# A change to a kernel

A Trainium2 kernel in raw Bass. Each change is traced through the code before it is run; then its result is given, and at the end why.

## The inputs

From the reference program:

~~~python
kernel_name = 'mk_hybrid_d1_jaxref_r8_64bb93'
~~~

The reference program's inputs, by name, type and shape:

~~~text
L0_attn_a_x: float32 [8, 512, 128]
L0_attn_a_Wq: float32 [128, 128]
L0_attn_a_Wk: float32 [128, 128]
L0_attn_a_Wv: float32 [128, 128]
L0_attn_a_Wb: float32 [16, 128]
L0_attn_a_Wo: float32 [128, 128]
L0_attn_a_conv_q: float32 [128, 4]
L0_attn_a_conv_k: float32 [128, 4]
L0_attn_a_conv_v: float32 [128, 4]
L0_attn_a_o_norm_w: float32 [8]
L0_attn_b_Wq: float32 [128, 128]
L0_attn_b_Wk: float32 [128, 128]
L0_attn_b_Wv: float32 [128, 128]
L0_attn_b_Wo: float32 [128, 128]
L0_attn_b_bo: float32 [128]
L0_ffn_Wg: float32 [128, 8]
L0_ffn_W1: float32 [8, 128, 256]
L0_ffn_W2: float32 [8, 256, 128]
~~~

## The kernel

This version passes the check below. Parts that the changes do not touch are left out, as marked.

~~~python
from contextlib import ExitStack
import concourse.bass as bass
from concourse import mybir
F32 = mybir.dt.float32
ALU = mybir.AluOpType
ACT = mybir.ActivationFunctionType
AX_X = mybir.AxisListType.X
B, L, D = 8, 512, 128
H, HD = 16, 8
KC = 4
E, FF = 8, 256
CH = 64
NCH = L // CH
NT = B * CH
J = NT // 128
NB = CH // 2
FC = FF // 128
HV = HD + 1
NP = H // 2
LN_EPS, DELTA_EPS, LIN_EPS = 1e-5, 1e-6, 1e-5
QSCALE = float(HD) ** -0.5
def due(count):
    return not isinstance(count, int) or count > 0
def held(eng, count):
    return count if isinstance(count, int) else eng.snap(eng.to_reg(count))
def bc(ap, axis, n):
    ap = ap.unsqueeze(axis)
    shape = list(ap.shape)
    shape[axis] = n
    return ap.to_broadcast(shape)
def build(nc, d, out):
    with ExitStack() as ctx:
        def sb(name, shape):
            return ctx.enter_context(nc.sbuf_tensor(name, shape, F32))
        def sem(name):
            return ctx.enter_context(nc.semaphore(name))
        ident = sb("ident", [128, 128])
# ... lines 38 to 40 left out
        state_mask = sb("state_mask", [128, H, HV])
        head_mask = sb("head_mask", [128, HD])
        wqkv = sb("wqkv", [128, 3, D])
        conv = sb("conv", [128, 3, KC, D])
        wtap = sb("wtap", [128, 3, KC, D])
        wbeta = sb("wbeta", [128, H])
        wo_a = sb("wo_a", [128, D])
# ... lines 48 to 56 left out
        w2 = sb("w2", [128, E, FC, D])
        eps_ln = sb("eps_ln", [128, 1])
        eps_on = sb("eps_on", [128, 1])
        one_col = sb("one_col", [128, 1])
        x_in = sb("x_in", [128, J, D])
        bn6 = sb("bn6", [128, J, 6])
        mv = sb("mv", [128, J, 2])
# ... lines 64 to 68 left out
        beta_T = sb("beta_T", [H, NT])
        sq = sb("sq", [128, 2, NT])
        rqk = sb("rqk", [128, 2, NT])
        pin = sb("pin", [128, 3, HD, CH])
        beta_p = sb("beta_p", [128, CH])
        q_p = sb("q_p", [128, HD, CH])
        k_p = sb("k_p", [128, HD, CH])
        nkb = sb("nkb", [128, HD, CH])
        prod_mem = sb("prod_mem", [128, CH * HD * HV])
        prod = prod_mem[:].rearrange("p (t m e) -> p t m e", t=CH, m=HD)
        u = sb("u", [128, NB, 2, HD])
        hist_mem = sb("hist_mem", [128, (NB + 1) * HD * HD * 3])
        hist = hist_mem[:].rearrange("p (n m d s) -> p n m d s", n=NB + 1, m=HD, d=HD)
        dots = sb("dots", [128, 2, NB, HD])
        ng = sb("ng", [128, NB])
        nqk = sb("nqk", [128, NB])
        oq_mem = sb("oq_mem", [128, NB * HD * HD])
        oq = oq_mem[:].rearrange("p (n m d) -> p n m d", n=NB, m=HD)
        ofix = sb("ofix", [128, NB, HD])
        o_p = sb("o_p", [128, HD, CH])
        o_T = sb("o_T", [128, NT])
        osq = sb("osq", [128, NT])
# ... lines 91 to 132 left out
        x3 = oq_mem[:, 2 * NT:3 * NT].rearrange("p (j d) -> p j d", j=J)
        bank = ctx.enter_context(nc.psum_tensor("bank", [128, 8, 512], F32))
        TB, QB, KB, MB, XB, ZB, YB = 0, 1, 2, 3, 4, 5, 7
        s_qkv = nc.dram_tensor("s_qkv", [3, B, D, CH], F32, kind="Internal").ap()
        s_beta = nc.dram_tensor("s_beta", [B, H, CH], F32, kind="Internal").ap()
        s_o = nc.dram_tensor("s_o", [B, H, HD, CH], F32, kind="Internal").ap()
        s_x = nc.dram_tensor("s_x", [NCH, 128, J * D], F32, kind="Internal").ap()
        go, w_loaded, taps_ready = sem("go"), sem("w_loaded"), sem("taps_ready")
        pool_ready = sem("pool_ready")
# ... lines 142 to 146 left out
        beta_ready, silu_ready = sem("beta_ready"), sem("silu_ready")
        squared, norms, norm_max = sem("squared"), sem("norms"), sem("norm_max")
        norm_log, norm_ready, qk_ready = sem("norm_log"), sem("norm_ready"), sem("qk_ready")
        qkv_stored, pairs_loaded = sem("qkv_stored"), sem("pairs_loaded")
        pairs_taken, dot_ready = sem("pairs_taken"), sem("dot_ready")
        scal_ready, step, o_part = sem("scal_ready"), sem("step"), sem("o_part")
        o_ready, o_stored, o_loaded = sem("o_ready"), sem("o_stored"), sem("o_loaded")
        o_squared, o_norms, o_log = sem("o_squared"), sem("o_norms"), sem("o_log")
        o_rnorm, on_ready, o_projected = sem("o_rnorm"), sem("on_ready"), sem("o_projected")
        xr_loaded = sem("xr_loaded")
# ... lines 157 to 172 left out
        lin_transposed, linT_ready, lin_projected = sem("lin_transposed"), sem("linT_ready"), sem("lin_projected")
        x3_ready = sem("x3_ready")
        psum_inv = sem("psum_inv")
        WEIGHTS = [(ident, d["ident"]), (wqkv, d["wqkv"]), (conv, d["conv"]), (wbeta, d["wbeta"]),
                   (ones_block, d["ones_block"]), (wo_a, d["wo_a"]), (onorm, d["onorm"]), (wg, d["wg"]),
                   (lower, d["lower"]), (w1, d["w1"]), (w2, d["w2"]), (causal, d["causal"]),
                   (state_mask, d["state_mask"]), (head_mask, d["head_mask"]), (wqk_b, d["wqk_b"]),
                   (wv_b, d["wv_b"]), (wo_b, d["wo_b"]), (bo_row, d["bo_row"])]
        ALL_W = 16 * len(WEIGHTS)
        block = ctx.enter_context(nc.Block())
        @block.sync
        def _(sp):
            def load_x(c):
                taken = held(sp, J * c)
                sp.wait_ge(go, 1)
                if due(taken):
                    sp.wait_ge(xn_ready, taken)
                sp.dma_start(x_in[:].rearrange("p j d -> p (j d)"), d["x"][c]).then_inc(x_loaded, 16)
            def pairs(c):
                one, two, three = held(sp, c + 1), held(sp, 2 * (c + 1)), held(sp, 3 * (c + 1))
                read, stored, taken = held(sp, 16 * 4 * c), held(sp, 16 * 4 * (c + 1)), held(sp, 5 * c)
                sp.wait_ge(go, 1)
                sp.wait_ge(qk_ready, two)
                sp.wait_ge(silu_ready, three)
                sp.wait_ge(beta_ready, one)
                if due(read):
                    sp.wait_ge(pairs_loaded, read)
                for z in range(3):
                    sp.dma_start(s_qkv[z].rearrange("b p t -> p b t"),
                                 qkv[:, z, :].rearrange("p (b t) -> p b t", b=B)).then_inc(qkv_stored, 16)
                sp.dma_start(s_beta.rearrange("b h t -> h b t"),
                             beta_T[:].rearrange("h (b t) -> h b t", b=B)).then_inc(qkv_stored, 16)
                sp.wait_ge(go, 1)
                sp.wait_ge(qkv_stored, stored)
                if due(taken):
                    sp.wait_ge(pairs_taken, taken)
                for z in range(3):
                    sp.dma_start(pin[:, z].rearrange("p d t -> p (d t)"),
                                 s_qkv[z].rearrange("b (h d) t -> (b h) (d t)", h=H)).then_inc(pairs_loaded, 16)
                sp.dma_start(beta_p[:], s_beta.rearrange("b h t -> (b h) t")).then_inc(pairs_loaded, 16)
            def heads_out(c):
                last, this, stored = held(sp, c), held(sp, c + 1), held(sp, 16 * (c + 1))
                sp.wait_ge(go, 1)
                sp.wait_ge(o_ready, this)
                sp.dma_start(s_o.rearrange("b h m t -> (b h) (m t)"),
                             o_p[:].rearrange("p m t -> p (m t)")).then_inc(o_stored, 16)
                sp.wait_ge(go, 1)
                if due(last):
                    sp.wait_ge(x1_ready, last)
                sp.dma_start(x_r[:].rearrange("p j d -> p (j d)"), d["x"][c]).then_inc(xr_loaded, 16)
                sp.wait_ge(go, 1)
                sp.wait_ge(o_stored, stored)
                if due(last):
                    sp.wait_ge(on_ready, last)
                sp.dma_start(o_T[:].rearrange("p (b t) -> p b t", b=B),
                             s_o.rearrange("b h m t -> (h m) b t")).then_inc(o_loaded, 16)
            def store_mid(c):
                this = held(sp, c + 1)
                sp.wait_ge(go, 1)
                sp.wait_ge(x2_ready, this)
                sp.dma_start(s_x[c], x2[:].rearrange("p j d -> p (j d)")).then_inc(x2_stored, 16)
            def load_mid(c):
                last, stored = held(sp, c), held(sp, 16 * (c + 1))
                sp.wait_ge(go, 1)
                sp.wait_ge(x2_stored, stored)
                if due(last):
                    sp.wait_ge(x3_ready, last)
                sp.dma_start(x_b[:].rearrange("p j d -> p (j d)"), s_x[c]).then_inc(xb_loaded, 16)
# ... lines 241 to 246 left out
            for dst, src in WEIGHTS:
                sp.dma_start(dst[:], src).then_inc(w_loaded, 16)
            load_x(1)
            pairs(0)
            load_x(2)
            pairs(1)
            heads_out(0)
            load_x(3)
            pairs(2)
            store_mid(0)
            with sp.Fori(2, NCH - 2) as i:
                heads_out(i - 1)
                load_x(i + 2)
                pairs(i + 1)
                store_mid(i - 1)
            heads_out(NCH - 3)
            pairs(NCH - 1)
            store_mid(NCH - 3)
            heads_out(NCH - 2)
            store_mid(NCH - 2)
            heads_out(NCH - 1)
            store_mid(NCH - 1)
            load_mid(0)
            load_mid(1)
# ... lines 271 to 277 left out
        def _(pool):
            nc.gpsimd.memset(one_col[:], 1.0).then_inc(go, 1)
            nc.gpsimd.memset(xnT[:, :, 0:KC - 1], 0.0).then_inc(pool_ready, 1)
            nc.gpsimd.memset(eps_ln[:], LN_EPS).then_inc(pool_ready, 1)
            nc.gpsimd.memset(eps_on[:], DELTA_EPS).then_inc(pool_ready, 1)
            nc.gpsimd.memset(ones_row[:], 1.0).then_inc(pool_ready, 1)
            nc.gpsimd.memset(state[:].rearrange("p b h e -> p (b h e)"), 0.0).then_inc(pool_ready, 1)
            nc.gpsimd.memset(v_bd[:].rearrange("p b n r e -> p (b n r e)"), 0.0).then_inc(pool_ready, 1)
            pool.wait_ge(pool_ready, 6)
            for par in range(2):
                nc.gpsimd.memset(v_bd[64 * par:64 * par + 64, :, :, par, HD], 1.0).then_inc(pool_ready, 1)
        POOL_ALL = 8
        @block.scalar
        def _(act):
            def prep_rstd(c):
                act.wait_ge(mv_ready, J * (c + 1))
                nc.scalar.activation(rstd[:], mv[:, :, 1], ACT.Ln, bias=eps_ln[:]).then_inc(rstd_log, 1)
                act.wait_ge(rstd_log, c + 1)
                nc.scalar.activation(rstd[:], rstd[:], ACT.Exp, scale=-0.5).then_inc(rstd_ready, 1)
# ... lines 297 to 323 left out
            def prep_square(c):
                act.wait_ge(silu_ready, 3 * c + 2)
                nc.scalar.activation(sq[:], qkv[:, 0:2], ACT.Square).then_inc(squared, 1)
            def prep_norm(c):
                act.wait_ge(norm_max, c + 1)
                nc.scalar.activation(rqk[:], rqk[:], ACT.Ln).then_inc(norm_log, 1)
                act.wait_ge(norm_log, c + 1)
                nc.scalar.activation(rqk[:], rqk[:], ACT.Exp, scale=-0.5).then_inc(norm_ready, 1)
            def out_square(c):
                act.wait_ge(o_loaded, 16 * (c + 1))
                nc.scalar.activation(osq[:], o_T[:], ACT.Square).then_inc(o_squared, 1)
            def out_norm(c):
# ... lines 336 to 374 left out
            def moe_expert(n, e):
                if e + 2 < E:
                    moe_scale(n, e + 2)
                moe_relu(n, e)
                if e + 1 < E:
                    moe_xeT(n, e + 1)
            def moe_end(n):
                act.wait_ge(y_part, E * (n + 1))
                nc.scalar.copy(yT[:], bank[:, YB, :]).then_inc(yT_ready, 1)
            def prep(c, first=False):
                prep_rstd(c)
                prep_xnT(c, first)
                for z in range(3):
                    prep_sigmoid(c, z)
                prep_beta(c)
                prep_square(c)
                prep_norm(c)
            def out_moe(c):
                out_square(c)
                out_norm(c)
                moe_rstd(c)
                moe_xfT(c)
                moe_exp(c)
                moe_start(c)
                for e in range(E):
                    moe_expert(c, e)
                moe_end(c)
            def both(i):
                c, n = i + 1, i - 1
                prep_rstd(c)
                prep_xnT(c)
                out_square(n)
# ... lines 407 to 448 left out
            act.wait_ge(go, 1)
            act.wait_ge(pool_ready, POOL_ALL)
            prep(0, first=True)
            prep(1)
            both(1)
            with act.Fori(2, NCH - 1) as i:
                both(i)
            out_moe(NCH - 2)
            out_moe(NCH - 1)
            def lin_pre(c):
                prep_rstd(NCH + c)
                lin_xT(c)
# ... lines 461 to 501 left out
        def _(pe):
# ... lines 503 to 580 left out
            def moe_expert(n, e):
                moe_up(n, e)
                if e + 1 < E:
                    moe_xe(n, e + 1)
                if e >= 1:
                    moe_down(n, e - 1)
            def moe_end(n):
                moe_down(n, E - 1)
                pe.wait_ge(yT_ready, n + 1)
                for j in range(J):
                    last = nc.tensor.transpose(bank[:, YB, 128 * j:128 * j + 128], yT[:, 128 * j:128 * j + 128], ident[:])
                last.then_inc(y_transposed, 1)
            def prep(c):
                prep_transpose(c)
                for z in range(3):
                    prep_project(c, z)
                prep_beta(c)
                prep_norms(c)
            def out_moe(c):
                out_norms(c)
                out_project(c)
                moe_transpose(c)
                moe_route(c)
                moe_xe(c, 0)
                for e in range(E):
                    moe_expert(c, e)
                moe_end(c)
            def both(i):
                c, n = i + 1, i - 1
                prep_transpose(c)
                out_norms(n)
                prep_project(c, 0)
                out_project(n)
                prep_project(c, 1)
                moe_transpose(n)
                prep_project(c, 2)
                moe_route(n)
                prep_beta(c)
                prep_norms(c)
                moe_xe(n, 0)
                for e in range(E):
                    moe_expert(n, e)
                moe_end(n)
            pe.wait_ge(w_loaded, ALL_W)
            pe.wait_ge(pool_ready, POOL_ALL)
            pe.wait_ge(taps_ready, 2)
            prep(0)
            prep(1)
            both(1)
            with pe.Fori(2, NCH - 1) as i:
                both(i)
            out_moe(NCH - 2)
            out_moe(NCH - 1)
            def lin_project(c):
                pe.wait_ge(xnT_ready, NCH + c + 1)
                if due(3 * c):
# ... lines 637 to 716 left out
            def lin_pre(c):
                prep_transpose(NCH + c)
# ... lines 719 to 775 left out
        def _(dve):
# ... lines 777 to 789 left out
            def prep_stats(c):
                dve.wait_ge(x_loaded, 16 * (c + 1))
                stats(x_in, bn6, mv, bn_done, mv_ready, c)
            def prep_xn(c):
                dve.wait_ge(rstd_ready, c + 1)
                if due(c):
                    dve.wait_ge(xn_transposed, c)
                normed(xn, x_in, mv, rstd, xn_ready)
            def prep_silu(c, z):
                dve.wait_ge(sig_ready, 3 * c + z + 1)
                if z == 0:
                    if due(16 * 4 * c):
                        dve.wait_ge(qkv_stored, 16 * 4 * c)
                tt(qkv[:, z], bank[:, (QB, KB, QB)[z], :], sig[:, z], ALU.mult).then_inc(silu_ready, 1)
            def prep_norm_max(c):
                dve.wait_ge(norms, c + 1)
                ts(rqk[:], bank[:, QB:QB + 2, :], DELTA_EPS ** 2, None, ALU.max).then_inc(norm_max, 1)
            def prep_qk(c):
                dve.wait_ge(norm_ready, c + 1)
                stt(qkv[:, 0], qkv[:, 0], QSCALE, rqk[:, 0], ALU.mult, ALU.mult).then_inc(qk_ready, 1)
                tt(qkv[:, 1], qkv[:, 1], rqk[:, 1], ALU.mult).then_inc(qk_ready, 1)
            def delta_pre(c, first=False):
                dve.wait_ge(pairs_loaded, 16 * 4 * (c + 1))
                nc.vector.tensor_copy(q_p[:], pin[:, 0]).then_inc(pairs_taken, 1)
                nc.vector.tensor_copy(k_p[:], pin[:, 1]).then_inc(pairs_taken, 1)
                stt(nkb[:], pin[:, 1], -1.0, bc(beta_p[:], 1, HD), ALU.mult, ALU.mult).then_inc(pairs_taken, 1)
                tt(prod[:, :, :, HD].rearrange("p t m -> p m t"), pin[:, 2], bc(beta_p[:], 1, HD), ALU.mult
                   ).then_inc(pairs_taken, 1)
                if first:
                    nc.vector.memset(hist[:, 0, :, :, 2], 0.0).then_inc(pairs_taken, 1)
                else:
                    nc.vector.tensor_copy(hist[:, 0, :, :, 2], hist[:, NB, :, :, 2]).then_inc(pairs_taken, 1)
                dve.wait_ge(pairs_taken, 5 * c + 3)
                tt(dots[:, 0], nkb[:, :, 1::2].rearrange("p d n -> p n d"), k_p[:, :, 0::2].rearrange("p d n -> p n d"),
                   ALU.mult).then_inc(dot_ready, 1)
                tt(dots[:, 1], q_p[:, :, 0::2].rearrange("p d n -> p n d"), k_p[:, :, 1::2].rearrange("p d n -> p n d"),
                   ALU.mult).then_inc(dot_ready, 1)
                dve.wait_ge(dot_ready, 2 * c + 1)
                red(ng[:], dots[:, 0], AX_X, ALU.add).then_inc(scal_ready, 1)
                dve.wait_ge(dot_ready, 2 * c + 2)
                red(nqk[:], dots[:, 1], AX_X, ALU.add, negate=True).then_inc(scal_ready, 1)
                dve.wait_ge(pairs_taken, 5 * (c + 1))
                dve.wait_ge(scal_ready, 2 * (c + 1))
            def delta_block(c, n):
                at = 5 * (NB * c + n)
                s_in = hist[:, n, :, :, 2]
                if n:
                    if due(at):
                        dve.wait_ge(step, at)
                t = slice(2 * n, 2 * n + 2)
                tt(prod[:, t, :, 0:HD], bc(s_in, 1, 2), bc(nkb[:, :, t].rearrange("p d t -> p t d"), 2, HD), ALU.mult
                   ).then_inc(step, 1)
                dve.wait_ge(step, at + 1)
                red(u[:, n], prod[:, t], AX_X, ALU.add).then_inc(step, 1)
                dve.wait_ge(step, at + 2)
                stt(u[:, n, 1], u[:, n, 0], ng[:, n:n + 1], u[:, n, 1], ALU.mult, ALU.add).then_inc(step, 1)
                dve.wait_ge(step, at + 3)
                tt(hist[:, n, :, :, 0:2].rearrange("p m d s -> p s m d"), bc(u[:, n], 3, HD),
                   bc(k_p[:, :, t].rearrange("p d t -> p t d"), 2, HD), ALU.mult).then_inc(step, 1)
                dve.wait_ge(step, at + 4)
                red(hist[:, n + 1, :, :, 2], hist[:, n], AX_X, ALU.add).then_inc(step, 1)
            def delta_out(c):
                dve.wait_ge(step, 5 * NB * (c + 1))
                if due(16 * c):
                    dve.wait_ge(o_stored, 16 * c)
                for s in range(2):
                    if s:
                        dve.wait_ge(o_part, 5 * c + 3)
                    tt(oq, hist[:, 1:, :, :, 2], bc(q_p[:, :, s::2].rearrange("p d n -> p n d"), 2, HD), ALU.mult
                       ).then_inc(o_part, 1)
                    if s == 0:
                        tt(ofix[:], u[:, :, 1], bc(nqk[:], 2, HD), ALU.mult).then_inc(o_part, 1)
                    dve.wait_ge(o_part, 5 * c + (1, 4)[s])
                    red(o_p[:, :, s::2].rearrange("p m n -> p n m"), oq, AX_X, ALU.add).then_inc(o_part, 1)
                dve.wait_ge(o_part, 5 * (c + 1))
                o0 = o_p[:, :, 0::2].rearrange("p m n -> p n m")
                tt(o0, o0, ofix[:], ALU.add).then_inc(o_ready, 1)
            def out_on(c):
                dve.wait_ge(o_rnorm, c + 1)
                tt(on[:], o_T[:], orn[:], ALU.mult).then_inc(on_ready, 1)
            def out_residual(c):
                dve.wait_ge(o_projected, c + 1)
                dve.wait_ge(xr_loaded, 16 * (c + 1))
                tt(x1[:], x_r[:], bank[:, MB, :].rearrange("p (j d) -> p j d", j=J), ALU.add).then_inc(x1_ready, 1)
                dve.wait_ge(x1_ready, c + 1)
                stats(x1, bn6f, mvf, bnf_done, mvf_ready, c)
            def moe_xn(n, src):
                dve.wait_ge(rstdf_ready, n + 1)
                if due(E * n):
                    dve.wait_ge(xe_ready, E * n)
                normed(xf, src, mvf, rstdf, xf_ready)
# ... lines 881 to 908 left out
            def moe_residual(n, stored):
                dve.wait_ge(y_transposed, n + 1)
                if due(stored):
                    dve.wait_ge(x2_stored, stored)
                tt(x2[:], x1[:], bank[:, YB, :].rearrange("p (j d) -> p j d", j=J), ALU.add).then_inc(x2_ready, 1)
            dve.wait_ge(w_loaded, ALL_W)
            tt(wtap[:], bc(wqkv[:], 2, KC), conv[:], ALU.mult).then_inc(taps_ready, 1)
            ts(wo_n[:], wo_a[:], onorm[:], None, ALU.mult).then_inc(taps_ready, 1)
            dve.wait_ge(pool_ready, POOL_ALL)
            def prep_all(c):
                prep_stats(c)
                prep_xn(c)
                for z in range(3):
                    prep_silu(c, z)
                prep_norm_max(c)
                prep_qk(c)
            def step1(i, prep=True, moe=True, first=False):
                c, n = i + 1, i - 1
                delta_pre(i, first)
                for blk in range(NB):
                    delta_block(i, blk)
                    if prep:
                        if blk == 0:
                            prep_stats(c)
                        elif blk == 1:
                            prep_xn(c)
                        elif blk in (5, 7, 10):
                            prep_silu(c, (5, 7, 10).index(blk))
                        elif blk == 13:
                            prep_norm_max(c)
                        elif blk == 15:
                            prep_qk(c)
                    if moe:
                        if blk == 4:
                            out_on(n)
                        elif blk == 6:
                            out_residual(n)
                        elif blk == 8:
                            moe_xn(n, x1)
                        elif blk == 11:
                            moe_rank(n)
                        elif blk == 12:
                            moe_gate(n)
                delta_out(i)
                if moe:
                    moe_residual(n, 16 * n)
            prep_all(0)
            step1(0, moe=False, first=True)
            step1(1)
            with dve.Fori(2, NCH - 1) as i:
                step1(i)
            step1(NCH - 1, prep=False)
            n = NCH - 1
            out_on(n)
            out_residual(n)
            moe_xn(n, x1)
            moe_rank(n)
            moe_gate(n)
            moe_residual(n, 16 * n)
            def lin_pre(c):
                dve.wait_ge(xb_loaded, 16 * (c + 1))
                stats(x_b, bn6, mv, bn_done, mv_ready, NCH + c)
# ... lines 971 to 1063 left out
def kernel(**inputs):
# ... lines 1065 to 1075 left out
    arrays = {
# ... lines 1077 to 1081 left out
        "onorm": np.tile(a("attn_a_o_norm_w"), H)[:, None],
# ... lines 1083 to 1098 left out
    d = {k: nc.dram_tensor("in_" + k, v.shape, mybir.dt.from_np(v.dtype), kind="ExternalInput").ap()
         for k, v in arrays.items()}
    out = nc.dram_tensor("out_x", (NCH, 128, J * D), F32, kind="ExternalOutput").ap()
# ... lines 1102 to 1106 left out
~~~

## The check

Each version is built for the chip and then run in the instruction-level simulator with its race detector on. The run must end, and the outputs must be finite and agree with the reference within bounds. A version can fail by a data race, a semaphore race, a deadlock, NaN or inf, wrong values, a read of memory that it has not written, or a refusal by the build. The simulator fills memory that was never written with NaN and refuses most reads of bytes that still belong to an earlier tile.

## Change 1, to the kernel above

~~~diff
--- before.py
+++ after.py
@@ -13,7 +13,10 @@
 NCH = L // CH
 NT = B * CH
 J = NT // 128
-NB = CH // 2
+BS = 4
+NB = CH // BS
+O_GROUPS = ((0, 8), (8, 13), (13, 16))
+PAIRS = BS * (BS - 1) // 2
 FC = FF // 128
 HV = HD + 1
 NP = H // 2
@@ -41,7 +44,6 @@
         state_mask = sb("state_mask", [128, H, HV])
         head_mask = sb("head_mask", [128, HD])
         wqkv = sb("wqkv", [128, 3, D])
-        conv = sb("conv", [128, 3, KC, D])
         wtap = sb("wtap", [128, 3, KC, D])
         wbeta = sb("wbeta", [128, H])
         wo_a = sb("wo_a", [128, D])
@@ -57,6 +59,8 @@
         w2 = sb("w2", [128, E, FC, D])
         eps_ln = sb("eps_ln", [128, 1])
         eps_on = sb("eps_on", [128, 1])
+        eps_l2 = sb("eps_l2", [128, 1])
+        neg_l2 = sb("neg_l2", [128, 1])
         one_col = sb("one_col", [128, 1])
         x_in = sb("x_in", [128, J, D])
         bn6 = sb("bn6", [128, J, 6])
@@ -69,22 +73,22 @@
         beta_T = sb("beta_T", [H, NT])
         sq = sb("sq", [128, 2, NT])
         rqk = sb("rqk", [128, 2, NT])
-        pin = sb("pin", [128, 3, HD, CH])
+        pin = sb("pin", [128, 2, HD, CH])
         beta_p = sb("beta_p", [128, CH])
         q_p = sb("q_p", [128, HD, CH])
         k_p = sb("k_p", [128, HD, CH])
-        nkb = sb("nkb", [128, HD, CH])
+        wv = sb("wv", [128, 2 * HD, CH])
+        kk = sb("kk", [128, HD, PAIRS, NB])
+        wv_part = sb("wv_part", [128, 2 * HD, BS - 1, NB])
+        nw = sb("nw", [128, HD, CH])
         prod_mem = sb("prod_mem", [128, CH * HD * HV])
         prod = prod_mem[:].rearrange("p (t m e) -> p t m e", t=CH, m=HD)
-        u = sb("u", [128, NB, 2, HD])
-        hist_mem = sb("hist_mem", [128, (NB + 1) * HD * HD * 3])
+        u = sb("u", [128, NB, BS, HD])
+        hist_mem = sb("hist_mem", [128, (NB + 1) * HD * HD * (BS + 1)])
         hist = hist_mem[:].rearrange("p (n m d s) -> p n m d s", n=NB + 1, m=HD, d=HD)
-        dots = sb("dots", [128, 2, NB, HD])
-        ng = sb("ng", [128, NB])
-        nqk = sb("nqk", [128, NB])
-        oq_mem = sb("oq_mem", [128, NB * HD * HD])
-        oq = oq_mem[:].rearrange("p (n m d) -> p n m d", n=NB, m=HD)
-        ofix = sb("ofix", [128, NB, HD])
+        qk = sb("qk", [128, HD, BS, NB])
+        oq_mem = sb("oq_mem", [128, 8 * BS * HD * HD])
+        ofix = sb("ofix", [128, BS, NB, HD])
         o_p = sb("o_p", [128, HD, CH])
         o_T = sb("o_T", [128, NT])
         osq = sb("osq", [128, NT])
@@ -133,8 +137,8 @@
         x3 = oq_mem[:, 2 * NT:3 * NT].rearrange("p (j d) -> p j d", j=J)
         bank = ctx.enter_context(nc.psum_tensor("bank", [128, 8, 512], F32))
         TB, QB, KB, MB, XB, ZB, YB = 0, 1, 2, 3, 4, 5, 7
-        s_qkv = nc.dram_tensor("s_qkv", [3, B, D, CH], F32, kind="Internal").ap()
-        s_beta = nc.dram_tensor("s_beta", [B, H, CH], F32, kind="Internal").ap()
+        s_qkv = nc.dram_tensor("s_qkv", [NCH, 3, B, D, CH], F32, kind="Internal").ap()
+        s_beta = nc.dram_tensor("s_beta", [NCH, B, H, CH], F32, kind="Internal").ap()
         s_o = nc.dram_tensor("s_o", [B, H, HD, CH], F32, kind="Internal").ap()
         s_x = nc.dram_tensor("s_x", [NCH, 128, J * D], F32, kind="Internal").ap()
         go, w_loaded, taps_ready = sem("go"), sem("w_loaded"), sem("taps_ready")
@@ -147,10 +151,9 @@
         beta_ready, silu_ready = sem("beta_ready"), sem("silu_ready")
         squared, norms, norm_max = sem("squared"), sem("norms"), sem("norm_max")
         norm_log, norm_ready, qk_ready = sem("norm_log"), sem("norm_ready"), sem("qk_ready")
-        qkv_stored, pairs_loaded = sem("qkv_stored"), sem("pairs_loaded")
-        pairs_taken, dot_ready = sem("pairs_taken"), sem("dot_ready")
-        scal_ready, step, o_part = sem("scal_ready"), sem("step"), sem("o_part")
-        o_ready, o_stored, o_loaded = sem("o_ready"), sem("o_stored"), sem("o_loaded")
+        qkv_stored, kv_loaded, q_loaded = sem("qkv_stored"), sem("kv_loaded"), sem("q_loaded")
+        pre, taken, step, o_part = sem("pre"), sem("taken"), sem("step"), sem("o_part")
+        o_stored, o_loaded = sem("o_stored"), sem("o_loaded")
         o_squared, o_norms, o_log = sem("o_squared"), sem("o_norms"), sem("o_log")
         o_rnorm, on_ready, o_projected = sem("o_rnorm"), sem("on_ready"), sem("o_projected")
         xr_loaded = sem("xr_loaded")
@@ -173,12 +176,17 @@
         lin_transposed, linT_ready, lin_projected = sem("lin_transposed"), sem("linT_ready"), sem("lin_projected")
         x3_ready = sem("x3_ready")
         psum_inv = sem("psum_inv")
-        WEIGHTS = [(ident, d["ident"]), (wqkv, d["wqkv"]), (conv, d["conv"]), (wbeta, d["wbeta"]),
+        WEIGHTS = [(ident, d["ident"]), (wqkv, d["wqkv"]), (wtap, d["conv"]), (wbeta, d["wbeta"]),
                    (ones_block, d["ones_block"]), (wo_a, d["wo_a"]), (onorm, d["onorm"]), (wg, d["wg"]),
                    (lower, d["lower"]), (w1, d["w1"]), (w2, d["w2"]), (causal, d["causal"]),
                    (state_mask, d["state_mask"]), (head_mask, d["head_mask"]), (wqk_b, d["wqk_b"]),
                    (wv_b, d["wv_b"]), (wo_b, d["wo_b"]), (bo_row, d["bo_row"])]
         ALL_W = 16 * len(WEIGHTS)
+        POOL_ALL = 10
+        TAKES = 4
+        FIRST = [i * (BS - 1) - i * (i - 1) // 2 for i in range(BS)]
+        PRE_OPS = 2 + (BS - 1) + 3 + 2 * (BS - 1)
+        OUT_OPS = 3 + 3 + 13 * len(O_GROUPS)
         block = ctx.enter_context(nc.Block())
         @block.sync
         def _(sp):
@@ -188,32 +196,39 @@
                 if due(taken):
                     sp.wait_ge(xn_ready, taken)
                 sp.dma_start(x_in[:].rearrange("p j d -> p (j d)"), d["x"][c]).then_inc(x_loaded, 16)
-            def pairs(c):
+            def pairs_out(c):
                 one, two, three = held(sp, c + 1), held(sp, 2 * (c + 1)), held(sp, 3 * (c + 1))
-                read, stored, taken = held(sp, 16 * 4 * c), held(sp, 16 * 4 * (c + 1)), held(sp, 5 * c)
                 sp.wait_ge(go, 1)
                 sp.wait_ge(qk_ready, two)
                 sp.wait_ge(silu_ready, three)
                 sp.wait_ge(beta_ready, one)
-                if due(read):
-                    sp.wait_ge(pairs_loaded, read)
                 for z in range(3):
-                    sp.dma_start(s_qkv[z].rearrange("b p t -> p b t"),
+                    sp.dma_start(s_qkv[c, z].rearrange("b p t -> p b t"),
                                  qkv[:, z, :].rearrange("p (b t) -> p b t", b=B)).then_inc(qkv_stored, 16)
-                sp.dma_start(s_beta.rearrange("b h t -> h b t"),
+                sp.dma_start(s_beta[c].rearrange("b h t -> h b t"),
                              beta_T[:].rearrange("h (b t) -> h b t", b=B)).then_inc(qkv_stored, 16)
+            def pairs_in(c):
+                stored, last = held(sp, 16 * 4 * (c + 1)), held(sp, TAKES * c)
                 sp.wait_ge(go, 1)
                 sp.wait_ge(qkv_stored, stored)
-                if due(taken):
-                    sp.wait_ge(pairs_taken, taken)
-                for z in range(3):
+                if due(last):
+                    sp.wait_ge(taken, last)
+                for z in range(2):
                     sp.dma_start(pin[:, z].rearrange("p d t -> p (d t)"),
-                                 s_qkv[z].rearrange("b (h d) t -> (b h) (d t)", h=H)).then_inc(pairs_loaded, 16)
-                sp.dma_start(beta_p[:], s_beta.rearrange("b h t -> (b h) t")).then_inc(pairs_loaded, 16)
+                                 s_qkv[c, z + 1].rearrange("b (h d) t -> (b h) (d t)", h=H)).then_inc(kv_loaded, 16)
+                sp.dma_start(beta_p[:], s_beta[c].rearrange("b h t -> (b h) t")).then_inc(kv_loaded, 16)
+            def q_in(c):
+                last, stored = held(sp, OUT_OPS * c), held(sp, 16 * 4 * (c + 1))
+                sp.wait_ge(go, 1)
+                sp.wait_ge(qkv_stored, stored)
+                if due(last):
+                    sp.wait_ge(o_part, last)
+                sp.dma_start(q_p[:].rearrange("p d t -> p (d t)"),
+                             s_qkv[c, 0].rearrange("b (h d) t -> (b h) (d t)", h=H)).then_inc(q_loaded, 16)
             def heads_out(c):
-                last, this, stored = held(sp, c), held(sp, c + 1), held(sp, 16 * (c + 1))
+                last, this, stored = held(sp, c), held(sp, OUT_OPS * (c + 1)), held(sp, 16 * (c + 1))
                 sp.wait_ge(go, 1)
-                sp.wait_ge(o_ready, this)
+                sp.wait_ge(o_part, this)
                 sp.dma_start(s_o.rearrange("b h m t -> (b h) (m t)"),
                              o_p[:].rearrange("p m t -> p (m t)")).then_inc(o_stored, 16)
                 sp.wait_ge(go, 1)
@@ -247,24 +262,40 @@
             for dst, src in WEIGHTS:
                 sp.dma_start(dst[:], src).then_inc(w_loaded, 16)
             load_x(1)
-            pairs(0)
+            pairs_out(0)
+            pairs_in(0)
             load_x(2)
-            pairs(1)
+            pairs_out(1)
+            pairs_in(1)
+            q_in(0)
+            load_x(3)
+            pairs_out(2)
+            pairs_in(2)
             heads_out(0)
-            load_x(3)
-            pairs(2)
-            store_mid(0)
-            with sp.Fori(2, NCH - 2) as i:
+            q_in(1)
+            load_x(4)
+            pairs_out(3)
+            with sp.Fori(2, NCH - 3) as i:
+                pairs_in(i + 1)
                 heads_out(i - 1)
-                load_x(i + 2)
-                pairs(i + 1)
-                store_mid(i - 1)
+                q_in(i)
+                load_x(i + 3)
+                store_mid(i - 2)
+                pairs_out(i + 2)
+            pairs_in(NCH - 2)
+            heads_out(NCH - 4)
+            q_in(NCH - 3)
+            store_mid(NCH - 5)
+            pairs_out(NCH - 1)
+            pairs_in(NCH - 1)
             heads_out(NCH - 3)
-            pairs(NCH - 1)
+            q_in(NCH - 2)
+            store_mid(NCH - 4)
+            heads_out(NCH - 2)
+            q_in(NCH - 1)
             store_mid(NCH - 3)
-            heads_out(NCH - 2)
+            heads_out(NCH - 1)
             store_mid(NCH - 2)
-            heads_out(NCH - 1)
             store_mid(NCH - 1)
             load_mid(0)
             load_mid(1)
@@ -280,13 +311,95 @@
             nc.gpsimd.memset(xnT[:, :, 0:KC - 1], 0.0).then_inc(pool_ready, 1)
             nc.gpsimd.memset(eps_ln[:], LN_EPS).then_inc(pool_ready, 1)
             nc.gpsimd.memset(eps_on[:], DELTA_EPS).then_inc(pool_ready, 1)
+            nc.gpsimd.memset(eps_l2[:], DELTA_EPS ** 2).then_inc(pool_ready, 1)
+            nc.gpsimd.memset(neg_l2[:], -DELTA_EPS ** 2).then_inc(pool_ready, 1)
             nc.gpsimd.memset(ones_row[:], 1.0).then_inc(pool_ready, 1)
             nc.gpsimd.memset(state[:].rearrange("p b h e -> p (b h e)"), 0.0).then_inc(pool_ready, 1)
             nc.gpsimd.memset(v_bd[:].rearrange("p b n r e -> p (b n r e)"), 0.0).then_inc(pool_ready, 1)
-            pool.wait_ge(pool_ready, 6)
+            pool.wait_ge(pool_ready, 8)
             for par in range(2):
                 nc.gpsimd.memset(v_bd[64 * par:64 * par + 64, :, :, par, HD], 1.0).then_inc(pool_ready, 1)
-        POOL_ALL = 8
+            tt = nc.gpsimd.tensor_tensor
+            def delta_pre(c):
+                base = PRE_OPS * c
+                keys, values = wv[:, 0:HD], wv[:, HD:2 * HD]
+                by_step = wv[:].rearrange("p f (n j) -> p f j n", j=BS)
+                k_step = pin[:, 0].rearrange("p d (n j) -> p d j n", j=BS)
+                pool.wait_ge(kv_loaded, 16 * 3 * (c + 1))
+                if due(c):
+                    pool.wait_ge(taken, TAKES * c)
+                tt(keys, pin[:, 0], bc(beta_p[:], 1, HD), ALU.mult).then_inc(pre, 1)
+                tt(values, pin[:, 1], bc(beta_p[:], 1, HD), ALU.mult).then_inc(pre, 1)
+                pool.wait_ge(pre, base + 1)
+                for i in range(BS - 1):
+                    tt(kk[:, :, FIRST[i]:FIRST[i + 1]], by_step[:, 0:HD, i + 1:], bc(k_step[:, :, i], 2, BS - 1 - i), ALU.mult
+                       ).then_inc(pre, 1)
+                for k in range(3):
+                    pool.wait_ge(pre, base + 2 + BS - 1 + k)
+                    half = HD >> (k + 1)
+                    tt(kk[:, 0:half], kk[:, 0:half], kk[:, half:2 * half], ALU.add).then_inc(pre, 1)
+                for i in range(BS - 1):
+                    part = wv_part[:, :, 0:BS - 1 - i]
+                    pool.wait_ge(pre, base + 2 + BS + 2 + 2 * i)
+                    tt(part, bc(by_step[:, :, i], 2, BS - 1 - i), bc(kk[:, 0, FIRST[i]:FIRST[i + 1]], 1, 2 * HD), ALU.mult
+                       ).then_inc(pre, 1)
+                    pool.wait_ge(pre, base + 2 + BS + 3 + 2 * i)
+                    tt(by_step[:, :, i + 1:], by_step[:, :, i + 1:], part, ALU.subtract).then_inc(pre, 1)
+            def delta_out(c):
+                base = OUT_OPS * c
+                q_step = q_p[:].rearrange("p d (n j) -> p d j n", j=BS)
+                k_step = k_p[:].rearrange("p d (n j) -> p d j n", j=BS)
+                o_step = o_p[:].rearrange("p m (n j) -> p m n j", j=BS)
+                pool.wait_ge(q_loaded, 16 * (c + 1))
+                pool.wait_ge(taken, TAKES * (c + 1))
+                tt(qk[:, :, 0], q_step[:, :, 0], k_step[:, :, 0], ALU.mult).then_inc(o_part, 1)
+                tt(qk[:, :, 1:3], bc(q_step[:, :, 1], 2, 2), k_step[:, :, 2:4], ALU.mult).then_inc(o_part, 1)
+                tt(qk[:, :, 3], q_step[:, :, 2], k_step[:, :, 3], ALU.mult).then_inc(o_part, 1)
+                for k in range(3):
+                    pool.wait_ge(o_part, base + 3 + k)
+                    half = HD >> (k + 1)
+                    tt(qk[:, 0:half], qk[:, 0:half], qk[:, half:2 * half], ALU.add).then_inc(o_part, 1)
+                if due(c):
+                    pool.wait_ge(o_stored, 16 * c)
+                for g, (first, end) in enumerate(O_GROUPS):
+                    at, n = base + 6 + 13 * g, slice(first, end)
+                    oq = oq_mem[:, 0:(end - first) * BS * HD * HD].rearrange("p (n j m d) -> p n j m d", j=BS, m=HD, d=HD)
+                    flat = oq_mem[:, 0:(end - first) * BS * HD * HD].rearrange("p (x d) -> p x d", d=HD)
+                    pool.wait_ge(step, BS * (NB * c + end))
+                    pool.wait_ge(o_part, at - 3 if g else at)
+                    for j in range(BS):
+                        s_at = hist[:, first + (j > 0):end + (j > 0), :, :, BS]
+                        tt(oq[:, :, j], s_at, bc(q_step[:, :, j, n].rearrange("p d n -> p n d"), 2, HD), ALU.mult
+                           ).then_inc(o_part, 1)
+                    fix = ofix[:, :, n]
+                    tt(fix[:, 0], u[:, n, 0], bc(qk[:, 0, 0, n], 2, HD), ALU.mult).then_inc(o_part, 1)
+                    tt(fix[:, 1:3], u[:, n, 2:4].rearrange("p n j m -> p j n m"), bc(qk[:, 0, 1:3, n], 3, HD), ALU.mult
+                       ).then_inc(o_part, 1)
+                    tt(fix[:, 3], u[:, n, 3], bc(qk[:, 0, 3, n], 2, HD), ALU.mult).then_inc(o_part, 1)
+                    pool.wait_ge(o_part, at + 4)
+                    tt(flat[:, :, 0:4], flat[:, :, 0:4], flat[:, :, 4:8], ALU.add).then_inc(o_part, 1)
+                    pool.wait_ge(o_part, at + 8)
+                    tt(flat[:, :, 0:2], flat[:, :, 0:2], flat[:, :, 2:4], ALU.add).then_inc(o_part, 1)
+                    pool.wait_ge(o_part, at + 9)
+                    tt(o_p[:, :, BS * first:BS * end].rearrange("p m t -> p t m"),
+                       flat[:, :, 0].rearrange("p (t m) -> p t m", m=HD), flat[:, :, 1].rearrange("p (t m) -> p t m", m=HD),
+                       ALU.add).then_inc(o_part, 1)
+                    pool.wait_ge(o_part, at + 10)
+                    tt(o_step[:, :, n, 0], o_step[:, :, n, 0], fix[:, 0].rearrange("p n m -> p m n"), ALU.add
+                       ).then_inc(o_part, 1)
+                    tt(o_step[:, :, n, 1:3].rearrange("p m n j -> p j m n"),
+                       o_step[:, :, n, 1:3].rearrange("p m n j -> p j m n"), fix[:, 1::2].rearrange("p j n m -> p j m n"),
+                       ALU.subtract).then_inc(o_part, 1)
+                    pool.wait_ge(o_part, at + 12)
+                    last = tt(o_step[:, :, n, 1], o_step[:, :, n, 1], fix[:, 2].rearrange("p n m -> p m n"), ALU.subtract)
+                    last.then_inc(o_part, 1)
+            delta_pre(0)
+            delta_pre(1)
+            delta_out(0)
+            with pool.Fori(1, NCH - 1) as i:
+                delta_pre(i + 1)
+                delta_out(i)
+            delta_out(NCH - 1)
         @block.scalar
         def _(act):
             def prep_rstd(c):
@@ -325,8 +438,10 @@
                 act.wait_ge(silu_ready, 3 * c + 2)
                 nc.scalar.activation(sq[:], qkv[:, 0:2], ACT.Square).then_inc(squared, 1)
             def prep_norm(c):
+                act.wait_ge(norms, c + 1)
+                nc.scalar.activation(rqk[:], bank[:, QB:QB + 2, :], ACT.Relu, bias=neg_l2[:]).then_inc(norm_max, 1)
                 act.wait_ge(norm_max, c + 1)
-                nc.scalar.activation(rqk[:], rqk[:], ACT.Ln).then_inc(norm_log, 1)
+                nc.scalar.activation(rqk[:], rqk[:], ACT.Ln, bias=eps_l2[:]).then_inc(norm_log, 1)
                 act.wait_ge(norm_log, c + 1)
                 nc.scalar.activation(rqk[:], rqk[:], ACT.Exp, scale=-0.5).then_inc(norm_ready, 1)
             def out_square(c):
@@ -400,7 +515,7 @@
                     moe_expert(c, e)
                 moe_end(c)
             def both(i):
-                c, n = i + 1, i - 1
+                c, n = i + 2, i - 1
                 prep_rstd(c)
                 prep_xnT(c)
                 out_square(n)
@@ -450,11 +565,12 @@
             act.wait_ge(pool_ready, POOL_ALL)
             prep(0, first=True)
             prep(1)
+            prep(2)
             both(1)
-            with act.Fori(2, NCH - 1) as i:
+            with act.Fori(2, NCH - 2) as i:
                 both(i)
-            out_moe(NCH - 2)
-            out_moe(NCH - 1)
+            for c in range(NCH - 3, NCH):
+                out_moe(c)
             def lin_pre(c):
                 prep_rstd(NCH + c)
                 lin_xT(c)
@@ -606,7 +722,7 @@
                     moe_expert(c, e)
                 moe_end(c)
             def both(i):
-                c, n = i + 1, i - 1
+                c, n = i + 2, i - 1
                 prep_transpose(c)
                 out_norms(n)
                 prep_project(c, 0)
@@ -626,11 +742,12 @@
             pe.wait_ge(taps_ready, 2)
             prep(0)
             prep(1)
+            prep(2)
             both(1)
-            with pe.Fori(2, NCH - 1) as i:
+            with pe.Fori(2, NCH - 2) as i:
                 both(i)
-            out_moe(NCH - 2)
-            out_moe(NCH - 1)
+            for c in range(NCH - 3, NCH):
+                out_moe(c)
             def lin_project(c):
                 pe.wait_ge(xnT_ready, NCH + c + 1)
                 if due(3 * c):
@@ -801,69 +918,39 @@
                     if due(16 * 4 * c):
                         dve.wait_ge(qkv_stored, 16 * 4 * c)
                 tt(qkv[:, z], bank[:, (QB, KB, QB)[z], :], sig[:, z], ALU.mult).then_inc(silu_ready, 1)
-            def prep_norm_max(c):
-                dve.wait_ge(norms, c + 1)
-                ts(rqk[:], bank[:, QB:QB + 2, :], DELTA_EPS ** 2, None, ALU.max).then_inc(norm_max, 1)
             def prep_qk(c):
                 dve.wait_ge(norm_ready, c + 1)
                 stt(qkv[:, 0], qkv[:, 0], QSCALE, rqk[:, 0], ALU.mult, ALU.mult).then_inc(qk_ready, 1)
                 tt(qkv[:, 1], qkv[:, 1], rqk[:, 1], ALU.mult).then_inc(qk_ready, 1)
-            def delta_pre(c, first=False):
-                dve.wait_ge(pairs_loaded, 16 * 4 * (c + 1))
-                nc.vector.tensor_copy(q_p[:], pin[:, 0]).then_inc(pairs_taken, 1)
-                nc.vector.tensor_copy(k_p[:], pin[:, 1]).then_inc(pairs_taken, 1)
-                stt(nkb[:], pin[:, 1], -1.0, bc(beta_p[:], 1, HD), ALU.mult, ALU.mult).then_inc(pairs_taken, 1)
-                tt(prod[:, :, :, HD].rearrange("p t m -> p m t"), pin[:, 2], bc(beta_p[:], 1, HD), ALU.mult
-                   ).then_inc(pairs_taken, 1)
+            def delta_take(c, first=False):
+                dve.wait_ge(pre, PRE_OPS * (c + 1))
+                nc.vector.tensor_copy(prod[:, :, :, HD].rearrange("p t m -> p m t"), wv[:, HD:2 * HD]).then_inc(taken, 1)
+                ts(nw[:], wv[:, 0:HD], -1.0, None, ALU.mult).then_inc(taken, 1)
                 if first:
-                    nc.vector.memset(hist[:, 0, :, :, 2], 0.0).then_inc(pairs_taken, 1)
+                    nc.vector.memset(hist[:, 0, :, :, BS], 0.0).then_inc(taken, 1)
                 else:
-                    nc.vector.tensor_copy(hist[:, 0, :, :, 2], hist[:, NB, :, :, 2]).then_inc(pairs_taken, 1)
-                dve.wait_ge(pairs_taken, 5 * c + 3)
-                tt(dots[:, 0], nkb[:, :, 1::2].rearrange("p d n -> p n d"), k_p[:, :, 0::2].rearrange("p d n -> p n d"),
-                   ALU.mult).then_inc(dot_ready, 1)
-                tt(dots[:, 1], q_p[:, :, 0::2].rearrange("p d n -> p n d"), k_p[:, :, 1::2].rearrange("p d n -> p n d"),
-                   ALU.mult).then_inc(dot_ready, 1)
-                dve.wait_ge(dot_ready, 2 * c + 1)
-                red(ng[:], dots[:, 0], AX_X, ALU.add).then_inc(scal_ready, 1)
-                dve.wait_ge(dot_ready, 2 * c + 2)
-                red(nqk[:], dots[:, 1], AX_X, ALU.add, negate=True).then_inc(scal_ready, 1)
-                dve.wait_ge(pairs_taken, 5 * (c + 1))
-                dve.wait_ge(scal_ready, 2 * (c + 1))
-            def delta_block(c, n):
-                at = 5 * (NB * c + n)
-                s_in = hist[:, n, :, :, 2]
+                    dve.wait_ge(o_part, OUT_OPS * (c - 1) + 6 + 13)
+                    nc.vector.tensor_copy(hist[:, 0, :, :, BS], hist[:, NB, :, :, BS]).then_inc(taken, 1)
+                nc.vector.tensor_copy(k_p[:], pin[:, 0]).then_inc(taken, 1)
+                dve.wait_ge(taken, TAKES * (c + 1))
+            def delta_block(c, n, first=False):
+                at = 4 * (NB * c + n)
+                s_in = hist[:, n, :, :, BS]
+                t = slice(BS * n, BS * n + BS)
+                for g, (begin, _) in enumerate(O_GROUPS):
+                    if g and n == begin - 1 and not first:
+                        dve.wait_ge(o_part, OUT_OPS * (c - 1) + 6 + 13 * (g + 1))
                 if n:
-                    if due(at):
-                        dve.wait_ge(step, at)
-                t = slice(2 * n, 2 * n + 2)
-                tt(prod[:, t, :, 0:HD], bc(s_in, 1, 2), bc(nkb[:, :, t].rearrange("p d t -> p t d"), 2, HD), ALU.mult
+                    dve.wait_ge(step, at)
+                tt(prod[:, t, :, 0:HD], bc(s_in, 1, BS), bc(nw[:, :, t].rearrange("p d t -> p t d"), 2, HD), ALU.mult
                    ).then_inc(step, 1)
                 dve.wait_ge(step, at + 1)
                 red(u[:, n], prod[:, t], AX_X, ALU.add).then_inc(step, 1)
                 dve.wait_ge(step, at + 2)
-                stt(u[:, n, 1], u[:, n, 0], ng[:, n:n + 1], u[:, n, 1], ALU.mult, ALU.add).then_inc(step, 1)
+                tt(hist[:, n, :, :, 0:BS].rearrange("p m d s -> p s m d"), bc(u[:, n], 3, HD),
+                   bc(k_p[:, :, t].rearrange("p d t -> p t d"), 2, HD), ALU.mult).then_inc(step, 1)
                 dve.wait_ge(step, at + 3)
-                tt(hist[:, n, :, :, 0:2].rearrange("p m d s -> p s m d"), bc(u[:, n], 3, HD),
-                   bc(k_p[:, :, t].rearrange("p d t -> p t d"), 2, HD), ALU.mult).then_inc(step, 1)
-                dve.wait_ge(step, at + 4)
-                red(hist[:, n + 1, :, :, 2], hist[:, n], AX_X, ALU.add).then_inc(step, 1)
-            def delta_out(c):
-                dve.wait_ge(step, 5 * NB * (c + 1))
-                if due(16 * c):
-                    dve.wait_ge(o_stored, 16 * c)
-                for s in range(2):
-                    if s:
-                        dve.wait_ge(o_part, 5 * c + 3)
-                    tt(oq, hist[:, 1:, :, :, 2], bc(q_p[:, :, s::2].rearrange("p d n -> p n d"), 2, HD), ALU.mult
-                       ).then_inc(o_part, 1)
-                    if s == 0:
-                        tt(ofix[:], u[:, :, 1], bc(nqk[:], 2, HD), ALU.mult).then_inc(o_part, 1)
-                    dve.wait_ge(o_part, 5 * c + (1, 4)[s])
-                    red(o_p[:, :, s::2].rearrange("p m n -> p n m"), oq, AX_X, ALU.add).then_inc(o_part, 1)
-                dve.wait_ge(o_part, 5 * (c + 1))
-                o0 = o_p[:, :, 0::2].rearrange("p m n -> p n m")
-                tt(o0, o0, ofix[:], ALU.add).then_inc(o_ready, 1)
+                red(hist[:, n + 1, :, :, BS], hist[:, n], AX_X, ALU.add).then_inc(step, 1)
             def out_on(c):
                 dve.wait_ge(o_rnorm, c + 1)
                 tt(on[:], o_T[:], orn[:], ALU.mult).then_inc(on_ready, 1)
@@ -912,7 +999,7 @@
                     dve.wait_ge(x2_stored, stored)
                 tt(x2[:], x1[:], bank[:, YB, :].rearrange("p (j d) -> p j d", j=J), ALU.add).then_inc(x2_ready, 1)
             dve.wait_ge(w_loaded, ALL_W)
-            tt(wtap[:], bc(wqkv[:], 2, KC), conv[:], ALU.mult).then_inc(taps_ready, 1)
+            tt(wtap[:], bc(wqkv[:], 2, KC), wtap[:], ALU.mult).then_inc(taps_ready, 1)
             ts(wo_n[:], wo_a[:], onorm[:], None, ALU.mult).then_inc(taps_ready, 1)
             dve.wait_ge(pool_ready, POOL_ALL)
             def prep_all(c):
@@ -920,45 +1007,44 @@
                 prep_xn(c)
                 for z in range(3):
                     prep_silu(c, z)
-                prep_norm_max(c)
                 prep_qk(c)
-            def step1(i, prep=True, moe=True, first=False):
-                c, n = i + 1, i - 1
-                delta_pre(i, first)
+            def step1(i, prep=True, moe=True, residual=True, first=False):
+                c, n = i + 2, i - 1
+                delta_take(i, first)
                 for blk in range(NB):
-                    delta_block(i, blk)
+                    delta_block(i, blk, first)
                     if prep:
                         if blk == 0:
                             prep_stats(c)
                         elif blk == 1:
                             prep_xn(c)
-                        elif blk in (5, 7, 10):
-                            prep_silu(c, (5, 7, 10).index(blk))
-                        elif blk == 13:
-                            prep_norm_max(c)
-                        elif blk == 15:
+                        elif blk in (6, 8, 10):
+                            prep_silu(c, (6, 8, 10).index(blk))
+                        elif blk == 14:
                             prep_qk(c)
+                    if residual and blk == 3:
+                        moe_residual(n - 1, 16 * (n - 1))
                     if moe:
-                        if blk == 4:
+                        if blk == 5:
                             out_on(n)
-                        elif blk == 6:
+                        elif blk == 7:
                             out_residual(n)
-                        elif blk == 8:
+                        elif blk == 9:
                             moe_xn(n, x1)
                         elif blk == 11:
                             moe_rank(n)
                         elif blk == 12:
                             moe_gate(n)
-                delta_out(i)
-                if moe:
-                    moe_residual(n, 16 * n)
             prep_all(0)
-            step1(0, moe=False, first=True)
-            step1(1)
-            with dve.Fori(2, NCH - 1) as i:
+            prep_all(1)
+            step1(0, moe=False, residual=False, first=True)
+            step1(1, residual=False)
+            with dve.Fori(2, NCH - 2) as i:
                 step1(i)
+            step1(NCH - 2, prep=False)
             step1(NCH - 1, prep=False)
             n = NCH - 1
+            moe_residual(n - 1, 16 * (n - 1))
             out_on(n)
             out_residual(n)
             moe_xn(n, x1)
~~~

### Trace

1. The hunks, in order.
 - Constants: `BS = 4`, `NB = 16`, `O_GROUPS`, `PAIRS = 6`.
 - SBUF: `conv`, `nkb`, `dots`, `ng`, `nqk` go. `wv`, `kk`, `wv_part`, `nw`, `qk`, `eps_l2`, `neg_l2` come. `pin`, `u`, `hist_mem`, `ofix` are reshaped.
 - DRAM: `s_qkv` and `s_beta` gain a chunk index.
 - Semaphores: `kv_loaded`, `q_loaded`, `pre`, `taken` come. `pairs_*`, `dot_ready`, `scal_ready`, `o_ready` go.
 - `conv` is loaded into `wtap`. `POOL_ALL = 10`.
 - SP: `pairs` splits into `pairs_out`, `pairs_in`, `q_in`, in a new order.
 - Pool: gains `delta_pre` and `delta_out`.
 - ACT: takes the norm clamp, and prep runs two chunks ahead. PE has the same shift.
 - DVE: `delta_take`, four-op blocks, the residual moved to block 3 of the next step.

2. Space, per partition. Removed: conv 6144, pin 2048, nkb 2048, dots 2048, ng and nqk 256, hist 6336-5440 = 896 floats = 3584; total 16128. Added: wv 4096, kk 3072, wv_part 3072, nw 2048, qk 2048, ofix 1024, two columns 8; total 15368. `oq_mem` stays at 2048 floats. Use falls. Aliases of `hist_mem` in the left-out lines cannot be judged.

3. Pool constants. Increments before the final pair: xnT, eps_ln, eps_on, eps_l2, neg_l2, ones_row, state, v_bd = 8, then 2 more = 10. That agrees with `pool.wait_ge(pool_ready, 8)` and `POOL_ALL = 10`. ACT reads `neg_l2` after that wait. Relu(x-1e-12) followed by Ln(.+1e-12) is the old clamp. `rqk` is rewritten only after `norms`, which follows silu of the chunk, which follows `qkv_stored` of the last chunk and so its `qk_ready`.

4. `delta_pre` counts: 2 + 3 + 3 + 6 = 14 = `PRE_OPS`. `FIRST` = 0, 3, 5, 6. The halving waits are base+5, 6, 7. The elimination waits are base+8+2i for the product and base+9+2i for the subtract, which is exact. Algebra: for j > i, wv_j -= (beta_j k_j . k_i) wv_i, applied to keys and values alike, is forward substitution. It gives u = values' - S keys', and `nw` carries the minus sign. Operands are SBUF with three free dims, as in the passing code's `hist` and `prod` operations. No PSUM is touched by Pool.

5. `delta_out` counts: 6 + 3*13 = 45 = `OUT_OPS`. Per group: 4 products, 3 fixes, 2 folds, 1 write of `o_p`, 3 corrections. Waits at+4, at+8, at+9, at+10, at+12 meet their producers. `at - 3` for g > 0 is the previous group's at+10, when `flat` has been read. Output: j=0 uses the entering state plus u0(k0.q0). j=1 subtracts u2(k2.q1) and u3(k3.q1). j=2 subtracts u3(k3.q2). j=3 subtracts nothing. `fix[:, 1::2]` picks 1 and 3, then `fix[:, 2]` follows. Correct.

6. Can DVE overwrite history that Pool still reads? Group 0 reads states 0..8 and u 0..7, group 1 reads states 8..13, group 2 reads 13..16. In chunk c, `delta_take` waits 45(c-1)+19. Block 7 writes state 8 after 45(c-1)+32, and block 12 writes state 13 after 45c. The `k_p` read by Pool ends before group 0. All closed by `dve.wait_ge(o_part, ...)`.

7. SP against the engines. `pairs_in(1)` needs taken 4, from `delta_take(0)` after pre 14. `pairs_out(2)` needs qk_ready 6, step 0 block 14. `pairs_in(2)` needs taken 8, whose o_part 19 needs q_loaded 16, issued earlier. In loop i=2, `pairs_in(3)` needs taken 12, `heads_out(1)` needs o_part 90, `load_x(5)` needs xn_ready 20, `store_mid(0)` needs the residual at step 2 block 3, and `pairs_out(4)` needs qk_ready 10. At the end, `store_mid(5)` is met in step 7 block 3 and `heads_out(7)` by o_part 360. No cycle appears in the printed lines.

8. Is `s_o` rewritten before `o_T` was loaded? `heads_out(c)` waits o_part 45(c+1). Group 2 needs step 64(c+1), whose last block lies after `out_on(c-1)` on DVE, and that follows the load through `o_rnorm`. Closed. `q_p` is guarded by o_part 45c, `o_p` by `o_stored`, and `pin` and `wv` by `taken`.

9. `delta_take` against the last block of the chunk before. Block 15 ends with `red(hist[:, n + 1, :, :, BS], hist[:, n], AX_X, ALU.add).then_inc(step, 1)`, which writes `hist[:, 16]` and brings step to 64 for c=0. The next DVE lines are `wait_ge(pre, 28)`, the copy into `prod`, `ts(nw...)`, `wait_ge(o_part, 19)`, then `tensor_copy(hist[:, 0, :, :, BS], hist[:, NB, :, :, BS])`. Is there a wait for step 64 before that read? Inside a chunk, `if n: dve.wait_ge(step, at)` does that work, but it is skipped at n=0, and it would come after the copy anyway. The removed `delta_out` opened with `dve.wait_ge(step, 5 * NB * (c + 1))`, which used to close exactly this read.

10. Does another semaphore imply step 64? o_part 19 is group 0 of `delta_out(0)`, which waited only `step` >= 4*8 = 32. `pre` 28 comes from `delta_pre(1)`, which waited kv_loaded 96 and taken 4. `pairs_in(1)` waited qkv_stored 128 and taken 4. None includes the final reduce. After block 15 no prep or MoE call runs, as the last is prep_qk at block 14. For c=2 the same holds: o_part 64 implies step 64+32 = 96, not 128. Each later chunk repeats it.

11. Does queue order close it? The Trainium skill's VectorE page says the DRAIN does not make a same-engine read-after-write safe, and that the semaphore is the ordering. It also reports that one intervening DVE operation removed the stale read in measurement, and here two intervene. On silicon the values may therefore come out right, yet no semaphore orders the write and the read. The surrounding code places a completion wait before each other printed dependent DVE read of this kind, even with an operation between, as in the old `dot_ready` pair.

12. Remaining places. The `wtap` in-place product follows `w_loaded`. The moved residual reads `x1` at block 3, before `out_residual` rewrites it at block 7. The `YB` guard on PE is in left-out lines.

13. Weighing. Arithmetic, counts, space and SP order close. The one open access is the read of `hist[:, NB]` in `delta_take(c)` for c >= 1, after the removed wait on `step`. It is present on every schedule and first met at chunk 1. The forecast is a data race on `hist_mem` reported between the block 15 reduce and the carry copy; the remaining doubt is whether the detector accepts same-engine order across two operations.

Verdict before the run: it fails with a data race (chance of passing: 30 in 100).

### Result

The version failed with a data race.

~~~text
RaceCondition: Single-core race (core 0)
READ(hist_mem) without proper synchronization with prior op WRITE(hist_mem) which is DVE instruction #121, but this READ is only synchronized with DVE instructions through #120.
Prior Instruction I-4459 : DVE TensorReduce wait:S[step]>=63 out=[dt.float32@hist_mem_set+5124:[[5440, 128], [5, 64]]] in=[dt.float32@hist_mem_set+4800:[[5440, 128], [5, 64], [1, 5]]] op=AluOpType.add axis=AxisListType.X  update:S[step]++1
Current Instruction I-4464 : DVE TensorCopy wait:S[o_part]>=19 out=[dt.float32@hist_mem_set+4:[[5440, 128], [5, 64]]] in=[dt.float32@hist_mem_set+5124:[[5440, 128], [5, 64]]]  update:S[taken]++1
~~~

## Trying a fix

Steps 9 and 10 found this fault. DVE instruction #121, I-4459, carries `step` from 63 to 64; the carry copy I-4464 waits only for `o_part` 19, hence the synchronization through #120. A repair can wait for the previous chunk's 64 block increments before that copy.

~~~diff
--- before.py
+++ after.py
@@ -930,4 +930,5 @@
                     nc.vector.memset(hist[:, 0, :, :, BS], 0.0).then_inc(taken, 1)
                 else:
+                    dve.wait_ge(step, 4 * NB * c)
                     dve.wait_ge(o_part, OUT_OPS * (c - 1) + 6 + 13)
                     nc.vector.tensor_copy(hist[:, 0, :, :, BS], hist[:, NB, :, :, BS]).then_inc(taken, 1)
~~~

The new wait is 64 at chunk 1 and 128 at chunk 2, exactly the increments of all earlier blocks, so the final reduce has completed before the carry copy. Those increments depend on nothing after the wait, so no deadlock is added. No space or count changes. The main risk is a second fault hidden until now, such as the shifted prep and residual against left-out guards or aliases of `hist_mem` and `oq_mem`. Chance of passing: 72 in 100.

The patched version passed the check.

The run confirms that one wait on `step` lets this version pass, though it was not run on a chip. The patch cures the fault: it adds just the missing order, and gives up an overlap of the last reduce with the carry copy, which was never safe. The `prod` copy and the `nw` product stay ahead of the wait. A wait after the last block in `step1` would also do, but would hold those two as well.

## Why change 1 failed

A DVE read of what an earlier DVE instruction wrote needs an explicit drain between them or a wait that implies the write's completion, directly or through a chain of other semaphores, because queue order is not enough. That queue order is not enough comes from the race message and from the Trainium skill's VectorE page. Before the change the carry copy was protected by `dve.wait_ge(step, 5 * NB * (c + 1))` in the DVE `delta_out`, which moved away. Harm on a chip is unclear: the measured effect of an intervening operation is no guarantee.

The trace in hindsight. The forecast before the first run was right. Steps 9 and 10 decided it, and both hold. The result settles the doubt in step 13: the detector does not accept same-engine order across two operations. Step 3's chain from `norms` to silu passes through `prep_norms`, whose body is left out, and step 12 leaves the `YB` guard to unseen lines. The trace named no second fault, and the patched version showed none under the check.

To carry over. When a per-chunk stage moves from one engine to another, list the completion waits it contained, and check whether a later same-engine read, such as a state carried into the next chunk, relied on one of them.
